# A change to a kernel

A Trainium2 kernel in raw Bass. Each change is traced through the code before it is run; then its result is given, and at the end why.

## The inputs

The reference program's inputs, by name, type and shape:

~~~text
L0_attn_x: float32 [4, 1024, 512]
L0_attn_Wqkv: float32 [512, 1536]
L0_attn_bqkv: float32 [1536]
L0_attn_Wo: float32 [512, 512]
L0_attn_bo: float32 [512]
L0_ffn_gate_up_packed: int32 [2816, 64]
L0_ffn_gate_up_scales: float16 [4, 2816]
L0_ffn_down_packed: int32 [512, 176]
L0_ffn_down_scales: float16 [11, 512]
~~~

## The kernel

This version passes the check below. Parts that the changes do not touch are left out, as marked.

~~~python
from contextlib import ExitStack
import numpy as np
import concourse.bass as bass
from concourse import mybir
ALU = mybir.AluOpType
ACT = mybir.ActivationFunctionType
AX = mybir.AxisListType
F32 = mybir.dt.float32
F16 = mybir.dt.float16
I32 = mybir.dt.int32
U32 = mybir.dt.uint32
P = 128
HEADS, DH = 16, 32
LN_EPS, RMS_EPS = 1e-5, 1e-6
X_SCALE = 64.0
W_SCALE = 64.0
QK_SCALE = 16.0
V_SCALE = 64.0
P_LOG_SCALE = float(np.log(4096.0))
F_SCALE = 2.0
# ... lines 21 to 27 left out
    dist = np.where(u > a, -1e30, (u - a) * QK_SCALE * QK_SCALE).astype(np.float32)
    slope = (slopes / (QK_SCALE * QK_SCALE)).astype(np.float32)
    slope = np.append(slope, np.float32(0))
    slope = np.ascontiguousarray(np.broadcast_to(np.concatenate([slope, -slope]), (P, 2 * (HEADS + 1))))
# ... lines 32 to 64 left out
def gated_attention_ffn(nc, x, wqkv, bqkv, wo, bo, gu_packed, gu_scales, dn_packed, dn_scales,
                        dist_t, slope_t, col_t, ident_t, ident16_t, gates, out):
    B, S, D = x.shape
    KT = D // P
    TT = S // P
    F = gu_packed.shape[0] // 2
    FT = F // P
    GROUPS = HEADS * DH // P
    HPG = P // DH
    SUBS = TT // GROUPS
    FW = SUBS * P
    QK_SLOTS = 4
    PRE_SLOTS = QK_SLOTS + TT
# ... lines 78 to 89 left out
    SP = sum(SP_WIDTH)
# ... lines 91 to 115 left out
    with ExitStack() as ctx:
        def sb(name, shape, dt):
            return ctx.enter_context(nc.sbuf_tensor(name, shape, dt))
        def sem(name):
            return ctx.enter_context(nc.semaphore(name))
        wqkv_sb = sb("wqkv_sb", [P, 2, KT, 3 * D], F16)
        wo_sb = sb("wo_sb", [P, 2, KT, D], F16)
        wgu_sb = sb("wgu_sb", [P, 2, KT, 2 * F], F16)
        wdn_sb = sb("wdn_sb", [P, 2, FT, D], F16)
        xT = sb("xT", [P, 2, KT, S], F16)
        vals = sb("vals", [P, TT, HEADS * 2 * DH], F16)
        vals_v = vals[:, :, :].rearrange("p t (h c d) -> p t h c d", h=HEADS, c=2)
        xo = sb("xo", [P, TT, D], F32)
        QN, Q4, K4 = SP, SP + 2 * S, SP + 3 * S
        att = sb("att", [P, SP + 4 * S], F32)
        scores_of = [att[:, SP_AT[k % 4]:SP_AT[k % 4] + (i + 1) * P] for k, i in enumerate(TILE)]
        qk_nat = att[:, QN:Q4].bitcast(F16).rearrange("p (t c s) -> p t c s", t=2, c=2)
        q4 = att[:, Q4:K4].bitcast(F16).rearrange("p (n s) -> p n s", n=2)
        k4 = att[:, K4:K4 + S].bitcast(F16).rearrange("p (n s) -> p n s", n=2)
        x_buf = att[:, 0:TT * D].rearrange("p (t d) -> p t d", t=TT)
        xr = att[:, Q4:Q4 + 4 * D].rearrange("p (n d) -> p n d", n=4)
        hT = sb("hT", [P, 2, FT, FW], F16)
# ... lines 138 to 146 stand in the diff
        slope = sb("slope", [P, 2 * (HEADS + 1)], F32)
        slope_v = slope[:, :].rearrange("p (c h) -> p c h", c=2)
        gslope = sb("gslope", [P, 2, HPG + 1], F32)
        col = sb("col", [P, 16], F32)
        colb = sb("colb", [P, 8], F32)
        stats = sb("stats", [P, TT, 6], F32)
# ... lines 153 to 155 left out
        neghalf = sb("neghalf", [P, TT], F32)
# ... lines 157 to 160 left out
        ssq = sb("ssq", [P, SUBS], F32)
        rbase = sb("rbase", [P, SUBS], F32)
        rr = sb("rr", [P, SUBS], F32)
        longs = ctx.enter_context(nc.psum_tensor("longs", [P, 1024], F32))
        shorts = ctx.enter_context(nc.psum_tensor("shorts", [P, 512], F32))
        pt = [ctx.enter_context(nc.psum_tensor(f"pt{i}", [P, 512], F32)) for i in range(2)]
# ... lines 167 to 176 stand in the diff
        base_done = sem("base_done")
        rstd_done = sem("rstd_done")
        xn_done = sem("xn_done")
        slot_full = sem("slot_full")
# ... lines 181 to 216 left out
        block = ctx.enter_context(nc.Block())
# ... lines 218 to 222 left out
        def _(sp):
            def load_tokens(b):
                sp.dma_start(x_buf[:, :, :], x_t[:, bass.ds(b * TT, TT), :]).then_inc(x_in, 16)
            def stack_head(b, g, j):
                if j == 0:
                    hold(sp, "sp", qk_lo, (b * GROUPS + g) * 4 + (4 + C))
                hold(sp, "sp", slot_full, b * SB + g * STEPS + (PRE_SLOTS + (j - 1) * TT + C))
                rows = slice(DH * j, DH * j + DH)
                for quarter in range(4):
                    place = slice(DH * quarter, DH * quarter + DH)
                    sp.dma_start(q4[place, j % 2, :], qk_nat[rows, 0, quarter // 2, :]).then_inc(q4_in[j % 2], 16)
                    sp.dma_start(k4[place, j % 2, :], qk_nat[rows, 1, quarter % 2, :]).then_inc(q4_in[j % 2], 16)
            def store_gates(b, g, q):
                hold(sp, "sp", g_done, (b * GROUPS + g) * SUBS + (q + 1 + C))
                sp.dma_start(gates[bass.ds((b * TT + g * SUBS + q) * P, P), :], gst[:, :]).then_inc(g_out, 16)
            def row(b, last):
                hold(sp, "sp", out_free, b * TT + C)
                for j in range(HPG):
                    stack_head(b, 0, j)
                with sp.Fori(0, GROUPS - 1) as g:
                    stack_head(b, g + 1, 0)
                    store_gates(b, g, 0)
                    stack_head(b, g + 1, 1)
                    store_gates(b, g, 1)
                    stack_head(b, g + 1, 2)
                    stack_head(b, g + 1, 3)
                store_gates(b, GROUPS - 1, 0)
                hold(sp, "sp", slot_full, b * SB + (PRE_SLOTS + GROUPS * STEPS + C))
                hold(sp, "sp", unit_full, b * UB + (TT + GROUPS * G_UNITS + C))
                if not last:
                    load_tokens(b + 1)
                store_gates(b, GROUPS - 1, 1)
                hold(sp, "sp", g_out, b * (TT * 16) + (TT * 16 + 16))
                for n in range(TT):
                    sp.wait_ge(out_free, b * TT + (n - 3 + C))
# ... lines 258 to 264 stand in the diff
            sp.wait_ge(g_out, B * TT * 16 + 16)
            sp.wait_ge(out_free, B * TT + C)
        @block.gpsimd
        def _(pool):
            for s in (nm_done, o_norm, h_lo, rstd_done, rr_done, res, out_free):
                pool.sem_inc(s, C)
            def token_scales(b):
                pool.wait_ge(base_done, b + (1 + C))
                nc.gpsimd.tensor_tensor(rstd[:, :], base[:, :], neghalf[:, :], ALU.pow).then_inc(rstd_done, 1)
            def exponent_bias(gs, s, neg_slope):
                hold(pool, "pool", slot_free, gs + (s + 1 + C))
                nc.gpsimd.tensor_scalar(nm[:, s % 4:s % 4 + 1], mx[:, s % 4:s % 4 + 1], neg_slope, P_LOG_SCALE,
                                        ALU.mult, ALU.add).then_inc(nm_done, 1)
            def group(b, g, prev, more):
                gs = pool.snap(b * SB + g * STEPS + PRE_SLOTS)
                it = pool.snap(b * GROUPS + g)
                for s in range(STEPS + (0 if more else 3)):
# ... lines 282 to 285 left out
                    if kind == "ffn":
                        pool.wait_ge(h_hi, it * FT + (i + 1 + C))
                        nc.gpsimd.tensor_tensor(hT[:, 1, i, :], th[:, i % 2 * FW:(i % 2 + 1) * FW], hT[:, 0, i, :],
                                                ALU.subtract).then_inc(h_lo, 1)
# ... lines 290 to 294 left out
                    if s > TT and s % TT == 1 or prev and s == 1:
# ... lines 296 to 298 left out
                        nc.gpsimd.tensor_tensor(xo[:, :, bass.ds((g * HPG + j) * DH, DH)], ored[:, :, :],
                                                rsum[:, :].unsqueeze(2).broadcast_to([P, TT, DH]),
                                                ALU.mult).then_inc(o_norm, 1)
# ... lines 302 to 304 left out
            def row(b, last):
                exponent_bias(pool.snap(b * SB + PRE_SLOTS), 0, slope_v[:, 1, 0:1])
                pool.wait_ge(res, b * TT + C)
                group(b, 0, False, True)
                with pool.Fori(1, GROUPS - 1) as g:
                    group(b, g, True, True)
                group(b, GROUPS - 1, True, False)
                for n in range(TT):
                    if n == 4 and not last:
                        token_scales(b + 1)
                    pool.wait_ge(fin, b * 2 * TT + (2 * n + 2 + C))
                    nc.gpsimd.tensor_tensor(xr[:, n % 4, :], gr[:, n % 4, :], xr[:, n % 4, :], ALU.add).then_inc(res, 1)
                    pool.wait_ge(res, b * TT + (n + 1 + C))
                    pool.dma_start(out_rows[bass.ds(b * S + n * P, P), :], xr[:, n % 4, :]).then_inc(out_done[n % 2], 16)
                    if n >= 1:
# ... lines 320 to 325 stand in the diff
        @block.tensor
        def _(pe):
            for s in (slot_full, unit_full, unit_used, work_full):
                pe.sem_inc(s, C)
            def fill_transposes(u0, u, source, blocks):
                pe.wait_ge(unit_lo, u0 + (u - 1 + C))
                for i in range(blocks):
                    mm = nc.tensor.transpose(pt[u % 2][:, i * P:(i + 1) * P], source(i), ident[:, :])
                mm.then_inc(unit_full, 1)
            def products(dst, pairs, part=0, parts=1):
                terms = [(l[a], r[c]) for l, r in pairs for a, c in ((0, 0), (0, 1), (1, 0))]
                n = len(terms)
                for i in range(part * n // parts, (part + 1) * n // parts):
                    mm = nc.tensor.matmul(dst, *terms[i], start=(i == 0), stop=(i == n - 1))
                return mm
# ... lines 341 to 343 left out
            def scores(gs, it, s):
# ... lines 345 to 350 left out
                for c in range(0, width, 512):
                    e = min(c + 512, width)
                    mm = nc.tensor.matmul((shorts, longs)[s % 2][:, c:e], q4[:, j % 2, i * P:(i + 1) * P],
                                          k4[:, j % 2, c:e], start=True, stop=True)
                mm.then_inc(slot_full, 1)
            def group(b, g, prev, more):
# ... lines 357 to 365 left out
                def times_values(s):
# ... lines 367 to 370 left out
                    for n, u in enumerate(units_of(s)):
                        pe.wait_ge(unit_lo, gu + (u + 1 + C))
                        for q in range(min(4, i + 1 - 4 * n)):
                            t = 4 * n + q
                            for c in range(2):
                                mm = nc.tensor.matmul(
# ... lines 377 to 379 left out
                        mm.then_inc(unit_used, 1)
                def piece(n, kind, i, part, parts):
# ... lines 382 to 384 left out
                    if kind == "ffn":
                        c0 = part * F + i * P
                        mm = products(bank[:, part * FW:(part + 1) * FW], [
                            ([wgu_sb[:, c, k, c0:c0 + P] for c in range(2)],
                             [xT[:, c, k, bass.ds(g * FW, FW)] for c in range(2)]) for k in range(KT)])
                    elif kind == "y":
                        if part == 0 and i == 0:
                            pe.wait_ge(h_lo, it * FT + (FT + C))
                        mm = products(bank[:, :], [
                            ([hT[:, c, k, i * P:(i + 1) * P] for c in range(2)],
                             [wdn_sb[:, c, k, :] for c in range(2)]) for k in range(FT)], part, parts)
                    else:
                        mm = products(bank[:, :], qk_pairs(g + 1, i // 2, i % 2), part, parts)
                    if part == parts - 1:
                        mm.then_inc(work_full, 1)
                n = 0
                for s in range(STEPS if more else STEPS + 2):
# ... lines 402 to 407 left out
                        scores(gs, it, s + 2)
                    for kind, i, part, parts in PLAN[more][s]:
                        piece(n, kind, i, part, parts)
# ... lines 411 to 417 stand in the diff
                    pe.wait_ge(xn_done, b * TT + (t + 1 + C))
                    fill_transposes(un, t, lambda i: x_buf[:, t, i * P:(i + 1) * P], KT)
                pe.wait_ge(unit_lo, un + (TT + C))
                for r in range(PRE_SLOTS):
                    pe.wait_ge(slot_free, sl + (max(r - 2, 0) + C))
                    if r < QK_SLOTS:
                        mm = products(three[r % 3], qk_pairs(0, r // 2, r % 2))
                    else:
                        t = r - QK_SLOTS
                        mm = products(three[r % 3], [
# ... lines 428 to 433 stand in the diff
                for s in range(2):
                    scores(sl + PRE_SLOTS, b * GROUPS, s)
                hold(pe, "pe", slot_free, sl + (PRE_SLOTS + C))
                group(b, 0, False, True)
                with pe.Fori(1, GROUPS - 1) as g:
                    group(b, g, True, True)
                group(b, GROUPS - 1, True, False)
                def turn_output(n):
                    if n == 0:
                        pe.wait_ge(o_norm, b * HEADS + (HEADS + C))
                    fill_transposes(un, TT + GROUPS * G_UNITS + n, lambda i: xo[:, n, i * P:(i + 1) * P], KT)
                turn_output(0)
                for n in range(TT):
                    if n + 1 < TT:
                        turn_output(n + 1)
                    pe.wait_ge(slot_free, sl + (PRE_SLOTS + GROUPS * STEPS + max(n - 2, 0) + C))
                    pe.wait_ge(unit_lo, un + (TT + GROUPS * G_UNITS + n + 1 + C))
                    products(three[n % 3], [
                        ([pt_sb[:, n % 4, c, k * P:(k + 1) * P] for c in range(2)],
# ... lines 453 to 459 stand in the diff
        @block.scalar
        def _(act):
            for s in (unit_hi, v_hi, qk_f32, qk_hi, exp_done, th_done, h_hi, ss_done):
                act.sem_inc(s, C)
            def unit_to_hi(u0, u, dst, width, rows):
# ... lines 465 to 468 left out
                nc.scalar.copy(dst, src).then_inc(unit_hi, 1)
            def qk_in_f32(it, g, n, src, full, value):
# ... lines 471 to 473 left out
                nc.scalar.activation(tf[:, :], src, ACT.Identity, bias=colb[:, bass.ds(g + 4 * t, 1)],
                                     scale=col[:, bass.ds(g + 4 * t, 1)]).then_inc(qk_f32, 1)
            def qk_to_hi(it, n):
                act.wait_ge(qk_f32, it * 4 + (n + 1 + C))
                nc.scalar.copy(qk_nat[:, n // 2, 0, n % 2 * 512:(n % 2 + 1) * 512], tf[:, :]).then_inc(qk_hi, 1)
            def group(b, g, prev, more):
# ... lines 480 to 491 left out
                def first_read(n, kind, i):
                    bank = work[BANK[n]]
                    if kind == "ffn":
# ... lines 495 to 499 left out
                        nc.scalar.activation(th[:, i % 2 * FW:(i % 2 + 1) * FW], bank[:, 0:FW], ACT.Tanh,
                                             scale=0.5 / (X_SCALE * F_SCALE)).then_inc(th_done, 1)
                    elif kind == "y":
                        act.wait_ge(work_full, gw + (n + 1 + C))
                        if i == 0:
                            act.wait_ge(h_lo, it * FT + (FT + C))
# ... lines 506 to 514 left out
                def second_read(n, kind, i):
                    if kind == "ffn":
                        act.wait_ge(work_free, gw + (n + 1 + C))
                        nc.scalar.copy(hT[:, 0, i, :], th[:, i % 2 * FW:(i % 2 + 1) * FW]).then_inc(h_hi, 1)
                    elif kind == "y":
                        act.wait_ge(ss_done, it * SUBS + (i + 1 + C))
                        act.wait_ge(rr_done, it * SUBS + (i + 1 + C))
                        nc.scalar.activation(th[:, :], work[BANK[n]][:, :], ACT.Tanh,
                                             scale=rr[:, i % SUBS:i % SUBS + 1]).then_inc(th_done, 1)
                    else:
                        qk_to_hi(it + 1, i)
                for s in range(STEPS if more else STEPS + 3):
# ... lines 527 to 529 left out
                    if (prev or s >= 1) and s <= STEPS:
                        for n, u in enumerate(units_of(s - 1)):
                            w = min(4, TILE[(s - 1) % TT] + 1 - 4 * n) * P
                            act.wait_ge(unit_used, it * G_UNITS + (u - 3 + C))
                            unit_to_hi(gu, u, pt_sb[:, u % 4, 0, 0:w], w, 0)
                    if s < STEPS:
# ... lines 536 to 542 stand in the diff
                    unit_to_hi(un, t, xT[:, 0, :, t * P:(t + 1) * P], KT * P, KT)
                act.wait_ge(fin, b * 2 * TT + C)
                act.wait_ge(res, b * TT + C)
# ... lines 546 to 556 stand in the diff
                with act.Fori(1, GROUPS - 1) as g:
                    group(b, g, True, True)
                group(b, GROUPS - 1, True, False)
                for n in range(TT):
# ... lines 561 to 567 stand in the diff
        @block.vector
        def _(dve):
            for s in (bn_done, mv_done, base_done, xn_done, slot_free, unit_lo, work_free, qk_lo, gslope_done,
                      o_read, rsum_done, ga_done, rb_done, g_done, fin):
                dve.sem_inc(s, C)
            def unit_to_lo(u0, u, dst, hi, width, rows):
# ... lines 574 to 577 left out
                nc.vector.tensor_tensor(dst, src, hi, ALU.subtract).then_inc(unit_lo, 1)
            def qk_to_lo(it, n):
# ... lines 580 to 582 left out
                nc.vector.tensor_tensor(qk_nat[:, t, 1, cols], tf[:, :], qk_nat[:, t, 0, cols],
                                        ALU.subtract).then_inc(qk_lo, 1)
# ... lines 585 to 592 left out
            def group(b, g, prev, more):
# ... lines 594 to 631 left out
                def last_read(n, kind, i):
                    if kind == "y":
# ... lines 634 to 638 left out
                        nc.vector.tensor_scalar(gst[:, :], th[:, :], rr[:, i % SUBS:i % SUBS + 1], None,
                                                ALU.mult).then_inc(g_done, 1)
# ... lines 641 to 659 left out
            def token_stats(b, t):
                nc.vector.bn_stats(stats[:, t, :], x_buf[:, t, :]).then_inc(bn_done, 1)
            def token_base(b):
                bt = dve.snap(b * TT)
                for t in range(TT):
                    hold(dve, "dve", bn_done, bt + (t + 1 + C))
                    nc.vector.bn_aggr(mv[:, t, :], stats[:, t, :]).then_inc(mv_done, 1)
                dve.wait_ge(mv_done, bt + (TT + C))
                nc.vector.tensor_scalar(base[:, :], mv[:, :, 1], X_SCALE ** -2, LN_EPS * X_SCALE ** -2,
                                        ALU.mult, ALU.add).then_inc(base_done, 1)
            def normalise(b, t):
                if t == 0:
# ... lines 672 to 678 stand in the diff
                    unit_to_lo(un, t, xT[:, 1, :, t * P:(t + 1) * P], xT[:, 0, :, t * P:(t + 1) * P], KT * P, KT)
                for n in range(QK_SLOTS):
# ... lines 681 to 686 stand in the diff
                    nc.vector.scalar_tensor_tensor(
# ... lines 688 to 693 stand in the diff
                sl = dve.snap(b * SB)
                bt = dve.snap(b * TT)
                group(b, 0, False, True)
                with dve.Fori(1, GROUPS - 1) as g:
                    group(b, g, True, True)
                group(b, GROUPS - 1, True, False)
                def combine(m):
                    dve.wait_ge(slot_full, sl + (PRE_SLOTS + GROUPS * STEPS + m + 1 + C))
                    dve.wait_ge(fin, bt * 2 + (2 * m + C))
                    nc.vector.scalar_tensor_tensor(out=tf[:, :], in0=three[m % 3],
                                                   scalar=1.0 / (V_SCALE * W_SCALE), in1=bo_sb[:, :],
                                                   op0=ALU.mult, op1=ALU.add).then_inc(fin, 1)
# ... lines 706 to 708 left out
                    nc.vector.tensor_tensor(gr[:, m % 4, :], tf[:, :], gr[:, m % 4, :], ALU.mult).then_inc(fin, 1)
                for n in range(TT):
                    unit_to_lo(un, TT + GROUPS * G_UNITS + n, pt_sb[:, n % 4, 1, :], pt_sb[:, n % 4, 0, :], 512, 0)
                    if not last:
                        if n == 0:
                            dve.wait_ge(x_in, b * 16 + 32)
# ... lines 715 to 717 left out
                        if n == TT // 2:
                            token_base(b + 1)
                    if n >= 1:
                        combine(n - 1)
                    if not last and n > TT // 2:
                        for t in range((n - 5) * TT // 3, (n - 4) * TT // 3):
                            normalise(b + 1, t)
# ... lines 725 to 870 stand in the diff
                nc.vector.tensor_scalar(scl[:, s0:s0 + DN_T * ng].rearrange("p (t g) -> p t g", t=DN_T),
                                        pd[:, :, g0:g0 + ng], unit, None, ALU.mult).then_inc(scl_done, 1)
# ... lines 873 to 930 stand in the diff
    import concourse.bacc as bacc
    from concourse.bass_utils import run_bass_kernel_spmd
    nc = bacc.Bacc("TRN2", target_bir_lowering=False, num_devices=1)
    arrays = {name: np.ascontiguousarray(inputs[name]) for name in _INS}
    arrays |= {f"const_{k}": v for k, v in shape_constants(arrays["L0_attn_x"].shape[1]).items()}
    args = [nc.dram_tensor(f"in_{k}", a.shape, mybir.dt.from_np(a.dtype), kind="ExternalInput").ap()
# ... lines 937 to 942 left out
~~~

## The check

Each version is built for the chip and then run in the instruction-level simulator with its race detector on. The run must end, and the outputs must be finite and agree with the reference within bounds. A version can fail by a data race, a semaphore race, a deadlock, NaN or inf, wrong values, a read of memory that it has not written, or a refusal by the build. The simulator fills memory that was never written with NaN and refuses most reads of bytes that still belong to an earlier tile. The race detector takes semaphore waits and drains, with what follows from them, as order. Queue order serves between TensorE's matmuls and transposes, except in the row-tile case below; on another engine it does not order a compute instruction's write after an earlier compute instruction's read, whatever the distance. It also counts as data races, when nothing orders them, two engines on one PSUM bank and 32-partition quadrant, reads included; two matmuls from different row tiles of one tiling mode into one bank and quadrant; and two Pool instructions in which different Q7 cores both read or both write the same 16 partitions, the cores being counted from each operand's start partition. A wait on an engine's compute instruction covers its earlier compute instructions. Most reads of SBUF or PSUM bytes last written under another tensor's name are refused, padding included.

## Change 1, to the kernel above

~~~diff
--- before.py
+++ after.py
@@ -138,9 +138,10 @@
         gr = hT[:, :, :, :].rearrange("p c k t -> p (c k t)")[:, 0:8 * D].bitcast(F32).rearrange("p (n d) -> p n d", n=4)
         pt_sb = sb("pt_sb", [P, 4, 2, 512], F16)
         dist = sb("dist", [P, S], F32)
-        tf = sb("tf", [P, 512], F32)
-        th = sb("th", [P, 512], F32)
-        gst = sb("gst", [P, D], F32)
+        tmp = sb("tmp", [P, 3 * 512], F32)
+        tf = tmp[:, 0:512]
+        th = tmp[:, 512:1024]
+        gst = tmp[:, 1024:1536]
         bo_sb = sb("bo_sb", [P, D], F32)
         ored = sb("ored", [P, TT, DH], F32)
         ident = sb("ident", [P, P], F32)
@@ -167,10 +168,67 @@
         three = [shorts[:, :], longs[:, 0:512], longs[:, 512:1024]]
         ops = ctx.enter_context(nc.psum_tensor("ops", [P, TT * 2 * DH], F32))
         work = [ctx.enter_context(nc.psum_tensor(f"work{i}", [P, 512], F32)) for i in range(2)]
-        prepare_weights(nc, wqkv, bqkv, wo, bo, gu_packed, gu_scales, dn_packed, dn_scales,
-                        dist_t, slope_t, col_t, ident_t, ident16_t, wqkv_sb, wo_sb, wgu_sb, wdn_sb,
-                        xo, vals, xT, att, hT, pt_sb, dist, slope, col, colb, ident, bo_sb, neghalf,
-                        [*three, work[1][:, :]], pt, work[0])
+        GU_T = 2 * FT
+        DN_T = D // P
+        WORDS = D // 8
+        DN_WORDS = F // 8
+        xo_f = xo[:, :, :].rearrange("p t d -> p (t d)")
+        wo_in = xo_f[:, 0:KT * D].rearrange("p (k d) -> p k d", k=KT)
+        gu_in = xo_f[:, KT * D:KT * D + GU_T * WORDS].bitcast(U32).rearrange("p (t w) -> p t w", t=GU_T)
+        signs = xo_f[:, 0:1024].bitcast(U32).rearrange("p (k w) -> p k w", k=4)
+        mags = [a.bitcast(U32).rearrange("p (k w) -> p k w", k=4) for a in (xo_f[:, 1024:2048], dist[:, :])]
+        dn_in = tmp[:, 512:512 + DN_T * DN_WORDS].bitcast(U32).rearrange("p (t w) -> p t w", t=DN_T)
+        vals_f = vals[:, :, :].rearrange("p t n -> p (t n)").bitcast(F32)
+        xT_f = xT[:, :, :, :].rearrange("p c k t -> p (c k t)").bitcast(F32)
+        wqkv_in = [a[:, n * 3 * D:(n + 1) * 3 * D] for a in (vals_f, xT_f) for n in range(2)]
+        hT_f = hT[:, :, :, :].rearrange("p c k t -> p (c k t)").bitcast(F32)
+        wf = [pt_sb[:, :, :, :].rearrange("p a b c -> p (a b c)").bitcast(F32), hT_f[:, 0:2048]]
+        gus_in = hT_f[:, 0:GU_T * P // 2].bitcast(F16)[0:KT, :]
+        dns_in = hT_f[:, 1408:1408 + D // 2].bitcast(F16)[0:FT, :]
+        assert GU_T * P // 2 <= 1408 and 1408 + D // 2 <= 2048
+        batches = []
+        for t0 in range(0, GU_T, 4):
+            n = min(4, GU_T - t0)
+            batches.append((gu_in[:, t0:t0 + n, :], t0 * KT, n, KT,
+                            [[wgu_sb[:, c, g, t0 * P:(t0 + n) * P] for c in range(2)] for g in range(KT)]))
+        scale0 = GU_T * KT
+        for g0 in range(0, FT, 4):
+            ng = min(4, FT - g0)
+            batches.append((dn_in[:, :, g0 * 16:(g0 + ng) * 16], scale0, DN_T, ng,
+                            [[wdn_sb[:, c, g0 + g, :] for c in range(2)] for g in range(ng)]))
+            scale0 += DN_T * ng
+        scl = hT_f[:, 2048:2048 + scale0]
+        ident16 = hT_f[:, 2200:2208].bitcast(F16)[0:16, :]
+        bv_in = hT_f[:, 2210:2210 + KT]
+        bv_rows = hT_f[:, 2220:2220 + KT * P].bitcast(F16).rearrange("p (c k m) -> p c k m", c=2, k=KT)
+        banks = [work[0][:, :], work[1][:, :], ops[:, :]]
+        first_of = [sum(x[3] for x in batches[:k]) for k in range(len(batches) + 1)]
+        def decoding_beside(r, decode, finish):
+            if r + 3 < len(batches):
+                decode(r + 3)
+            if r + 1 < len(batches):
+                finish(r + 1)
+        w_in = [sem(f"w_in{k}") for k in range(KT)]
+        wo_loaded = sem("wo_loaded")
+        gu_loaded = sem("gu_loaded")
+        dn_loaded = sem("dn_loaded")
+        scales_in = sem("scales_in")
+        ident_in = sem("ident_in")
+        small_in = sem("small_in")
+        dist_in = sem("dist_in")
+        split_hi = sem("split_hi")
+        split_lo = sem("split_lo")
+        scales_t = sem("scales_t")
+        bias_done = sem("bias_done")
+        bv_done = sem("bv_done")
+        bv_wo = sem("bv_wo")
+        scl_done = sem("scl_done")
+        bits = sem("bits")
+        codes = sem("codes")
+        wf_done = sem("wf_done")
+        bank_full = sem("bank_full")
+        bank_hi = sem("bank_hi")
+        bank_lo = sem("bank_lo")
         x_in = sem("x_in")
         bn_done = sem("bn_done")
         mv_done = sem("mv_done")
@@ -258,7 +316,15 @@
                     sp.dma_start(xr[:, n % 4, :], x_rows[bass.ds(b * S + n * P, P), :]).then_inc(xr_in[n % 4], 16)
                     sp.dma_start(gr[:, n % 4, :], gates[bass.ds(b * S + n * P, P), :]).then_inc(xr_in[n % 4], 16)
             sp.sem_inc(g_out, 16)
+            sp.dma_start(gu_in, gu_packed.bitcast(U32).rearrange("(t p) w -> p t w", p=P)).then_inc(gu_loaded, 16)
             load_tokens(0)
+            for k in range(KT):
+                sp.dma_start(wqkv_in[k], wqkv[k * P:(k + 1) * P, :]).then_inc(w_in[k], 16)
+            sp.dma_start(wo_in, wo.rearrange("(k p) d -> p k d", p=P)).then_inc(wo_loaded, 16)
+            sp.dma_start(dn_in, dn_packed.bitcast(U32).rearrange("(t p) w -> p t w", p=P)).then_inc(dn_loaded, 16)
+            sp.wait_ge(wf_done, 4 * (len(batches) // 2 * 2))
+            sp.dma_start(dist[:, :], dist_t).then_inc(dist_in, 16)
+            sp.wait_ge(dist_in, 16)
             with sp.Fori(0, B - 1) as b:
                 row(b, False)
             row(B - 1, True)
@@ -320,6 +386,17 @@
                         stored(b, n - 1)
                 stored(b, TT - 1)
             token_scales(0)
+            for k, (_, s0, no, ng, _) in enumerate(batches):
+                pool.wait_ge(codes, k + 1)
+                if k >= 2:
+                    pool.wait_ge(bank_full, first_of[k - 1])
+                blocks = no * ng
+                for q in range(4):
+                    nc.gpsimd.tensor_tensor(
+                        wf[k % 2][:, 0:blocks * P].rearrange("p (b w e) -> p b w e", b=blocks, e=8)[:, :, :, q::4],
+                        mags[k % 2][:, q, 0:blocks * 16].bitcast(F16).rearrange("p (b w e) -> p b w e", b=blocks, e=2),
+                        scl[:, s0:s0 + blocks].unsqueeze(2).unsqueeze(3).broadcast_to([P, blocks, 16, 2]),
+                        ALU.mult).then_inc(wf_done, 1)
             with pool.Fori(0, B - 1) as b:
                 row(b, False)
             row(B - 1, True)
@@ -411,7 +488,7 @@
                         n += part == parts - 1
                     if late:
                         times_values(s - 2)
-            def prepare(b):
+            def prepare(b, beside=None):
                 sl = pe.snap(b * SB)
                 un = pe.snap(b * UB)
                 for t in range(TT):
@@ -428,6 +505,8 @@
                             ([xT[:, c, k, t * P:(t + 1) * P] for c in range(2)],
                              [wqkv_sb[:, c, k, 2 * D:3 * D] for c in range(2)]) for k in range(KT)])
                     mm.then_inc(slot_full, 1)
+                    if beside:
+                        beside(r)
             def row(b, last):
                 sl = pe.snap(b * SB)
                 un = pe.snap(b * UB)
@@ -453,7 +532,34 @@
                          [wo_sb[:, c, k, :] for c in range(2)]) for k in range(KT)]).then_inc(slot_full, 1)
                 if not last:
                     prepare(b + 1)
-            prepare(0)
+            def transpose_batch(k):
+                _, _, no, ng, _ = batches[k]
+                pe.wait_ge(wf_done, 4 * (k + 1))
+                for g in range(ng):
+                    n = first_of[k] + g
+                    if n >= 3:
+                        pe.wait_ge(bank_lo, n - 2)
+                    for i in range(no):
+                        a = (i * ng + g) * P
+                        mm = nc.tensor.transpose(banks[n % 3][:, i * P:(i + 1) * P], wf[k % 2][:, a:a + P], ident[:, :])
+                    mm.then_inc(bank_full, 1)
+            pe.wait_ge(scales_in, 16 * 3)
+            pg = work[0][:, :].bitcast(F16)
+            for t in range(GU_T):
+                nc.tensor.transpose(pg[:, t * KT:(t + 1) * KT], gus_in[:, t * P:(t + 1) * P], ident16[0:KT, 0:KT])
+            pd = work[1][:, :].bitcast(F16)
+            for t in range(DN_T):
+                mm = nc.tensor.transpose(pd[:, t * 16:t * 16 + FT], dns_in[:, t * P:(t + 1) * P], ident16[0:FT, 0:FT])
+            mm.then_inc(scales_t, 1)
+            pe.wait_ge(ident_in, 16)
+            transpose_batch(0)
+            pe.wait_ge(split_lo, 1 + KT)
+            prepare(0, lambda r: decoding_beside(r, lambda k: None, transpose_batch))
+            pe.wait_ge(bv_done, 2)
+            pe.wait_ge(bank_lo, first_of[-1])
+            products(ops[:, :], [([bv_rows[:, a, k, :] for a in range(2)], [wo_sb[:, c, k, :] for c in range(2)])
+                                 for k in range(KT)]).then_inc(bv_wo, 1)
+            pe.wait_ge(bias_done, 2)
             with pe.Fori(0, B - 1) as b:
                 row(b, False)
             row(B - 1, True)
@@ -536,7 +642,7 @@
                         exponent(s)
                     if fill:
                         second_read(*fill)
-            def prepare(b):
+            def prepare(b, beside=None):
                 un = act.snap(b * UB)
                 sl = act.snap(b * SB)
                 for t in range(TT):
@@ -546,11 +652,15 @@
                 for n in range(QK_SLOTS):
                     qk_in_f32(b * GROUPS, 0, n, three[n % 3], slot_full, sl + (n + 1 + C))
                     qk_to_hi(b * GROUPS, n)
+                    if beside:
+                        beside(n)
                 for t in range(TT):
                     r = QK_SLOTS + t
                     act.wait_ge(slot_full, sl + (r + 1 + C))
                     nc.scalar.activation(vals_v[:, t, :, 0, :], three[r % 3].rearrange("p (h d) -> p h d", h=HEADS),
                                          ACT.Copy, scale=V_SCALE / (X_SCALE * W_SCALE)).then_inc(v_hi, 1)
+                    if beside:
+                        beside(r)
             def row(b, last):
                 un = act.snap(b * UB)
                 group(b, 0, False, True)
@@ -561,7 +671,32 @@
                     unit_to_hi(un, TT + GROUPS * G_UNITS + n, pt_sb[:, n % 4, 0, :], 512, 0)
                 if not last:
                     prepare(b + 1)
-            prepare(0)
+            act.dma_start(gus_in, gu_scales).then_inc(scales_in, 16)
+            act.dma_start(dns_in, dn_scales).then_inc(scales_in, 16)
+            act.dma_start(ident16, ident16_t[0:16, 0:16]).then_inc(scales_in, 16)
+            act.dma_start(ident[:, :], ident_t).then_inc(ident_in, 16)
+            act.dma_start(slope[:, :], slope_t).then_inc(small_in, 16)
+            act.dma_start(col[:, :], col_t).then_inc(small_in, 16)
+            with nc.allow_non_contiguous_dma(reason="1024 biases, once"):
+                act.dma_start(colb[:, :], bqkv[0:2 * D].rearrange("(t p) -> p t", p=P)).then_inc(small_in, 16)
+                act.dma_start(bv_in, bqkv[2 * D:3 * D].rearrange("(t p) -> p t", p=P)).then_inc(small_in, 16)
+            act.dma_start(bo_sb[:, :], bo.partition_broadcast(P)).then_inc(small_in, 16)
+            def split(source, hi, loaded):
+                act.wait_ge(loaded, 16)
+                nc.scalar.activation(hi, source, ACT.Copy, scale=W_SCALE).then_inc(split_hi, 1)
+            def batch_to_hi(k):
+                _, _, no, ng, dst = batches[k]
+                for g in range(ng):
+                    n = first_of[k] + g
+                    act.wait_ge(bank_full, n + 1)
+                    nc.scalar.copy(dst[g][0], banks[n % 3][:, 0:no * P]).then_inc(bank_hi, 1)
+            for k in range(KT):
+                split(wqkv_in[k], wqkv_sb[:, 0, k, :], w_in[k])
+            split(wo_in, wo_sb[:, 0, :, :], wo_loaded)
+            batch_to_hi(0)
+            act.wait_ge(split_lo, 1 + KT)
+            act.wait_ge(bias_done, 1)
+            prepare(0, lambda r: decoding_beside(r, lambda k: None, batch_to_hi))
             with act.Fori(0, B - 1) as b:
                 row(b, False)
             row(B - 1, True)
@@ -672,7 +807,7 @@
                     dve.wait_ge(rstd_done, b + (1 + C))
                 nc.vector.tensor_scalar(x_buf[:, t, :], x_buf[:, t, :], mv[:, t, 0:1], rstd[:, t:t + 1],
                                         ALU.subtract, ALU.mult).then_inc(xn_done, 1)
-            def prepare(b):
+            def prepare(b, beside=None):
                 un = dve.snap(b * UB)
                 sl = dve.snap(b * SB)
                 for t in range(TT):
@@ -681,6 +816,8 @@
                     dve.wait_ge(qk_f32, b * GROUPS * 4 + (n + 1 + C))
                     dve.sem_inc(slot_free, 1)
                     qk_to_lo(b * GROUPS, n)
+                    if beside:
+                        beside(n)
                 for t in range(TT):
                     r = QK_SLOTS + t
                     dve.wait_ge(v_hi, b * TT + (t + 1 + C))
@@ -688,6 +825,10 @@
                         out=vals_v[:, t, :, 1, :], in0=three[r % 3].rearrange("p (h d) -> p h d", h=HEADS),
                         scalar=V_SCALE / (X_SCALE * W_SCALE), in1=vals_v[:, t, :, 0, :],
                         op0=ALU.mult, op1=ALU.subtract).then_inc(slot_free, 1)
+                    if beside:
+                        beside(r)
+                if beside:
+                    dve.wait_ge(dist_in, 16)
                 masked_max(sl + PRE_SLOTS, un + TT, 0)
             def row(b, last):
                 un = dve.snap(b * UB)
@@ -725,146 +866,39 @@
                 combine(TT - 1)
                 if not last:
                     prepare(b + 1)
-            dve.wait_ge(x_in, 16)
-            for t in range(TT):
-                token_stats(0, t)
-            token_base(0)
-            for t in range(TT):
-                normalise(0, t)
-            prepare(0)
-            with dve.Fori(0, B - 1) as b:
-                row(b, False)
-            row(B - 1, True)
-def prepare_weights(nc, wqkv, bqkv, wo, bo, gu_packed, gu_scales, dn_packed, dn_scales,
-                    dist_t, slope_t, col_t, ident_t, ident16_t, wqkv_sb, wo_sb, wgu_sb, wdn_sb,
-                    xo, vals, xT, att, hT, pt_sb, dist, slope, col, colb, ident, bo_sb, neghalf,
-                    banks, pt, work):
-    D = wo.shape[0]
-    KT = D // P
-    GU_T = gu_packed.shape[0] // P
-    FT = GU_T // 2
-    WORDS = D // 8
-    DN_T = D // P
-    DN_WORDS = dn_packed.shape[1]
-    xo_f = xo[:, :, :].rearrange("p t d -> p (t d)")
-    wo_in = xo_f[:, 0:KT * D].rearrange("p (k d) -> p k d", k=KT)
-    gu_in = xo_f[:, KT * D:KT * D + GU_T * WORDS].bitcast(U32).rearrange("p (t w) -> p t w", t=GU_T)
-    vals_f = vals[:, :, :].rearrange("p t n -> p (t n)").bitcast(F32)
-    xT_f = xT[:, :, :, :].rearrange("p c k t -> p (c k t)").bitcast(F32)
-    wqkv_in = [a[:, n * 3 * D:(n + 1) * 3 * D] for a in (vals_f, xT_f) for n in range(2)]
-    att_f = att[:, :]
-    dn_in = att_f[:, 0:DN_T * DN_WORDS].bitcast(U32).rearrange("p (t w) -> p t w", t=DN_T)
-    o = DN_T * DN_WORDS
-    mags = att_f[:, o:o + 1024].bitcast(U32).rearrange("p (k w) -> p k w", k=4)
-    signs = att_f[:, o + 1024:o + 2048].bitcast(U32).rearrange("p (k w) -> p k w", k=4)
-    wf = att_f[:, o + 2048:o + 4096]
-    gus_in = pt_sb[:, :, :, :].rearrange("p a b c -> p (a b c)")[0:KT, 0:GU_T * P]
-    batches = []
-    for t0 in range(0, GU_T, 4):
-        n = min(4, GU_T - t0)
-        batches.append((gu_in[:, t0:t0 + n, :], t0 * KT, n, KT,
-                        [[wgu_sb[:, c, g, t0 * P:(t0 + n) * P] for c in range(2)] for g in range(KT)]))
-    scale0 = GU_T * KT
-    for g0 in range(0, FT, 4):
-        ng = min(4, FT - g0)
-        batches.append((dn_in[:, :, g0 * 16:(g0 + ng) * 16], scale0, DN_T, ng,
-                        [[wdn_sb[:, c, g0 + g, :] for c in range(2)] for g in range(ng)]))
-        scale0 += DN_T * ng
-    with ExitStack() as ctx:
-        def sem(name):
-            return ctx.enter_context(nc.semaphore(name))
-        hT_f = hT[:, :, :, :].rearrange("p c k t -> p (c k t)")
-        scl = hT_f[:, 0:2 * scale0].bitcast(F32)
-        dns = hT_f[:, 2 * scale0:2 * scale0 + D]
-        dns_in = dns[0:FT, :]
-        bv_in = att_f[:, o + 4096:o + 4096 + KT]
-        bv_rows = att_f[:, o + 4112:o + 4112 + KT * P].bitcast(F16).rearrange("p (c k m) -> p c k m", c=2, k=KT)
-        ident16 = hT_f[0:16, 2 * scale0 + D:2 * scale0 + D + 16]
-        w_in = [sem(f"w_in{k}") for k in range(KT)]
-        wo_loaded = sem("wo_loaded")
-        gu_loaded = sem("gu_loaded")
-        small_in = sem("small_in")
-        split_hi = sem("split_hi")
-        split_lo = sem("split_lo")
-        scales_t = sem("scales_t")
-        bias_done = sem("bias_done")
-        bv_done = sem("bv_done")
-        bv_wo = sem("bv_wo")
-        scl_done = sem("scl_done")
-        bits = sem("bits")
-        codes = sem("codes")
-        wf_done = sem("wf_done")
-        bank_full = sem("bank_full")
-        bank_hi = sem("bank_hi")
-        bank_lo = sem("bank_lo")
-        block = ctx.enter_context(nc.Block())
-        @block.sync
-        def _(sp):
-            sp.dma_start(gu_in, gu_packed.bitcast(U32).rearrange("(t p) w -> p t w", p=P)).then_inc(gu_loaded, 16)
-            sp.dma_start(dn_in, dn_packed.bitcast(U32).rearrange("(t p) w -> p t w", p=P)).then_inc(gu_loaded, 16)
-            sp.dma_start(gus_in, gu_scales).then_inc(gu_loaded, 16)
-            sp.dma_start(dns_in, dn_scales).then_inc(gu_loaded, 16)
-            sp.dma_start(ident16[:, :], ident16_t[0:16, 0:16]).then_inc(gu_loaded, 16)
-            sp.dma_start(ident[:, :], ident_t).then_inc(gu_loaded, 16)
-            for k in range(KT):
-                sp.dma_start(wqkv_in[k], wqkv[k * P:(k + 1) * P, :]).then_inc(w_in[k], 16)
-            sp.dma_start(wo_in, wo.rearrange("(k p) d -> p k d", p=P)).then_inc(wo_loaded, 16)
-            sp.dma_start(dist[:, :], dist_t).then_inc(small_in, 16)
-            sp.dma_start(slope[:, :], slope_t).then_inc(small_in, 16)
-            sp.dma_start(col[:, :], col_t).then_inc(small_in, 16)
-            with nc.allow_non_contiguous_dma(reason="1024 biases, once"):
-                sp.dma_start(colb[:, :], bqkv[0:2 * D].rearrange("(t p) -> p t", p=P)).then_inc(small_in, 16)
-                sp.dma_start(bv_in, bqkv[2 * D:3 * D].rearrange("(t p) -> p t", p=P)).then_inc(small_in, 16)
-            sp.dma_start(bo_sb[:, :], bo.partition_broadcast(P)).then_inc(small_in, 16)
-            sp.wait_ge(small_in, 16 * 6)
-        @block.tensor
-        def _(pe):
-            pe.wait_ge(gu_loaded, 16 * 6)
-            pg = pt[0][:, :].bitcast(F16)
-            for t in range(GU_T):
-                nc.tensor.transpose(pg[:, t * KT:(t + 1) * KT], gus_in[:, t * P:(t + 1) * P], ident16[0:KT, 0:KT])
-            pd = pt[1][:, :].bitcast(F16)
-            for t in range(DN_T):
-                mm = nc.tensor.transpose(pd[:, t * 16:t * 16 + FT], dns_in[:, t * P:(t + 1) * P], ident16[0:FT, 0:FT])
-            mm.then_inc(scales_t, 1)
-            pe.wait_ge(bv_done, 2)
-            terms = [(bv_rows[:, a, k, :], wo_sb[:, c, k, :]) for k in range(KT) for a, c in ((0, 0), (0, 1), (1, 0))]
-            for i, (l, r) in enumerate(terms):
-                mm = nc.tensor.matmul(work[:, :], l, r, start=(i == 0), stop=(i == len(terms) - 1))
-            mm.then_inc(bv_wo, 1)
-            n = 0
-            for k, (_, _, no, ng, _) in enumerate(batches):
-                pe.wait_ge(wf_done, 4 * (k + 1))
+            def decode(k):
+                words, _, no, ng, _ = batches[k]
+                nw = no * ng * 16
+                m = mags[k % 2]
+                if k >= 1:
+                    dve.wait_ge(codes, k)
+                if k >= 2:
+                    dve.wait_ge(wf_done, 4 * (k - 1))
+                for q in range(4):
+                    for dst, bit, mask in ((m, 9 - 4 * q, 0x0E000E00), (signs, 12 - 4 * q, 0x80008000)):
+                        op = ALU.logical_shift_left if bit >= 0 else ALU.logical_shift_right
+                        nc.vector.tensor_scalar(dst[:, q, 0:nw].rearrange("p (t w) -> p t w", t=no), words,
+                                                abs(bit), mask, op, ALU.bitwise_and).then_inc(bits, 1)
+                dve.wait_ge(bits, 8 * (k + 1))
+                nc.vector.tensor_tensor(m[:, :, 0:nw], m[:, :, 0:nw], signs[:, :, 0:nw],
+                                        ALU.bitwise_or).then_inc(codes, 1)
+            def batch_to_lo(k):
+                _, _, no, ng, dst = batches[k]
                 for g in range(ng):
-                    if n >= 4:
-                        pe.wait_ge(bank_lo, n - 3)
-                    for i in range(no):
-                        a = (i * ng + g) * P
-                        mm = nc.tensor.transpose(banks[n % 4][:, i * P:(i + 1) * P], wf[:, a:a + P], ident[:, :])
-                    mm.then_inc(bank_full, 1)
-                    n += 1
-        @block.scalar
-        def _(act):
-            def split(source, hi, loaded):
-                act.wait_ge(loaded, 16)
-                nc.scalar.activation(hi, source, ACT.Copy, scale=W_SCALE).then_inc(split_hi, 1)
-            split(wo_in, wo_sb[:, 0, :, :], wo_loaded)
-            for k in range(KT):
-                split(wqkv_in[k], wqkv_sb[:, 0, k, :], w_in[k])
-            n = 0
-            for _, _, no, ng, dst in batches:
-                for g in range(ng):
-                    act.wait_ge(bank_full, n + 1)
-                    nc.scalar.copy(dst[g][0], banks[n % 4][:, 0:no * P]).then_inc(bank_hi, 1)
-                    n += 1
-        @block.vector
-        def _(dve):
+                    n = first_of[k] + g
+                    dve.wait_ge(bank_hi, n + 1)
+                    nc.vector.tensor_tensor(dst[g][1], banks[n % 3][:, 0:no * P], dst[g][0],
+                                            ALU.subtract).then_inc(bank_lo, 1)
+            def split(n, source, hi, lo):
+                dve.wait_ge(split_hi, n + 1)
+                nc.vector.scalar_tensor_tensor(out=lo, in0=source, scalar=W_SCALE, in1=hi, op0=ALU.mult,
+                                               op1=ALU.subtract).then_inc(split_lo, 1)
             nc.vector.memset(neghalf[:, :], -0.5)
             unit = F_SCALE * 2.0 ** 14
             dve.wait_ge(scales_t, 1)
-            nc.vector.tensor_scalar(scl[:, 0:GU_T * KT], pt[0][:, :].bitcast(F16)[:, 0:GU_T * KT], unit, None,
+            nc.vector.tensor_scalar(scl[:, 0:GU_T * KT], work[0][:, :].bitcast(F16)[:, 0:GU_T * KT], unit, None,
                                     ALU.mult).then_inc(scl_done, 1)
-            pd = pt[1][:, :].bitcast(F16)[:, 0:DN_T * 16].rearrange("p (t g) -> p t g", t=DN_T)
+            pd = work[1][:, :].bitcast(F16)[:, 0:DN_T * 16].rearrange("p (t g) -> p t g", t=DN_T)
             s0, parts = GU_T * KT, 1
             for g0 in range(0, FT, 4):
                 ng = min(4, FT - g0)
@@ -873,58 +907,36 @@
                 s0 += DN_T * ng
                 parts += 1
             dve.wait_ge(scl_done, parts)
-            def decode(k):
-                words, s0, no, ng, _ = batches[k]
-                nw = no * ng * 16
-                if k >= 1:
-                    dve.wait_ge(wf_done, 4 * k)
-                for q in range(4):
-                    for dst, bit, mask in ((mags, 9 - 4 * q, 0x0E000E00), (signs, 12 - 4 * q, 0x80008000)):
-                        op = ALU.logical_shift_left if bit >= 0 else ALU.logical_shift_right
-                        nc.vector.tensor_scalar(dst[:, q, 0:nw].rearrange("p (t w) -> p t w", t=no), words,
-                                                abs(bit), mask, op, ALU.bitwise_and).then_inc(bits, 1)
-                dve.wait_ge(bits, 8 * (k + 1))
-                nc.vector.tensor_tensor(mags[:, :, 0:nw], mags[:, :, 0:nw], signs[:, :, 0:nw],
-                                        ALU.bitwise_or).then_inc(codes, 1)
-                dve.wait_ge(codes, k + 1)
-                blocks = no * ng
-                if k >= 1:
-                    dve.wait_ge(bank_full, sum(x[3] for x in batches[:k]))
-                for q in range(4):
-                    nc.vector.tensor_tensor(
-                        wf[:, 0:blocks * P].rearrange("p (b w e) -> p b w e", b=blocks, e=8)[:, :, :, q::4],
-                        mags[:, q, 0:nw].bitcast(F16).rearrange("p (b w e) -> p b w e", b=blocks, e=2),
-                        scl[:, s0:s0 + blocks].unsqueeze(2).unsqueeze(3).broadcast_to([P, blocks, 16, 2]),
-                        ALU.mult).then_inc(wf_done, 1)
-            def lows(k):
-                n = sum(x[3] for x in batches[:k])
-                _, _, no, ng, dst = batches[k]
-                for g in range(ng):
-                    dve.wait_ge(bank_hi, n + 1)
-                    nc.vector.tensor_tensor(dst[g][1], banks[n % 4][:, 0:no * P], dst[g][0],
-                                            ALU.subtract).then_inc(bank_lo, 1)
-                    n += 1
-            def split(k, source, hi, lo):
-                dve.wait_ge(split_hi, k + 1)
-                nc.vector.scalar_tensor_tensor(out=lo, in0=source, scalar=W_SCALE, in1=hi, op0=ALU.mult,
-                                               op1=ALU.subtract).then_inc(split_lo, 1)
-            split(0, wo_in, wo_sb[:, 0, :, :], wo_sb[:, 1, :, :])
-            dve.wait_ge(small_in, 16 * 6)
+            dve.wait_ge(x_in, 16)
+            for t in range(TT):
+                token_stats(0, t)
+            token_base(0)
+            for t in range(TT):
+                normalise(0, t)
+            for k in range(KT):
+                split(k, wqkv_in[k], wqkv_sb[:, 0, k, :], wqkv_sb[:, 1, k, :])
+            split(KT, wo_in, wo_sb[:, 0, :, :], wo_sb[:, 1, :, :])
+            dve.wait_ge(small_in, 16 * 5)
+            nc.vector.tensor_tensor(colb[:, :], colb[:, :], col[:, 8:16], ALU.mult).then_inc(bias_done, 1)
             rows = bv_in.unsqueeze(2).broadcast_to([P, KT, P])
             nc.vector.tensor_scalar(bv_rows[:, 0, :, :], rows, V_SCALE, None, ALU.mult).then_inc(bv_done, 1)
             dve.wait_ge(bv_done, 1)
             nc.vector.scalar_tensor_tensor(out=bv_rows[:, 1, :, :], in0=rows, scalar=V_SCALE, in1=bv_rows[:, 0, :, :],
                                            op0=ALU.mult, op1=ALU.subtract).then_inc(bv_done, 1)
-            for k in range(len(batches)):
-                decode(k)
-                if k < KT:
-                    split(k + 1, wqkv_in[k], wqkv_sb[:, 0, k, :], wqkv_sb[:, 1, k, :])
-                lows(k)
-            nc.vector.tensor_tensor(colb[:, :], colb[:, :], col[:, 8:16], ALU.mult).then_inc(bias_done, 1)
+            dve.wait_ge(gu_loaded, 16)
+            dve.wait_ge(dn_loaded, 16)
+            dve.wait_ge(split_lo, 1 + KT)
+            decode(0)
+            decode(1)
+            batch_to_lo(0)
+            decode(2)
+            prepare(0, lambda r: decoding_beside(r, decode, batch_to_lo))
             dve.wait_ge(bv_wo, 1)
-            nc.vector.scalar_tensor_tensor(out=bo_sb[:, :], in0=work[:, :], scalar=1.0 / (V_SCALE * W_SCALE),
+            nc.vector.scalar_tensor_tensor(out=bo_sb[:, :], in0=ops[:, :], scalar=1.0 / (V_SCALE * W_SCALE),
                                            in1=bo_sb[:, :], op0=ALU.mult, op1=ALU.add).then_inc(bias_done, 1)
-            dve.wait_ge(bias_done, 2)
+            with dve.Fori(0, B - 1) as b:
+                row(b, False)
+            row(B - 1, True)
 _INS = ["L0_attn_x", "L0_attn_Wqkv", "L0_attn_bqkv", "L0_attn_Wo", "L0_attn_bo", "L0_ffn_gate_up_packed",
         "L0_ffn_gate_up_scales", "L0_ffn_down_packed", "L0_ffn_down_scales"]
 def kernel(**inputs):
~~~

### Trace

1. Hunks in order.
- tf, th and gst become views of one tensor `tmp` [P, 1536] F32.
- `prepare_weights` goes. Its views are recast: staging in xo, dist, `tmp`, vals, xT, pt_sb and hT; banks work[0], work[1], ops; its semaphores join the main list, with new ones such as dn_loaded, scales_in, ident_in and dist_in.
- SP: the loads, then a wait on wf_done before the dist load.
- Pool: the `wf` multiplies move here from VectorE.
- PE: `beside` in prepare; scale transposes, batch transposes and the bias product into ops, then `pe.wait_ge(bias_done, 2)`.
- ACT: small loads, splits, `batch_to_hi`, `beside`.
- DVE: `beside` in prepare, a dist_in wait before masked_max, decode, lows, and the bo_sb update after prepare.

2. Sizes. D = 512, KT = 4. Two gate stores per group give SUBS = 2, TT = 8, S = 1024, FW = 256. The assert gives GU_T at most 22; bv_rows ending at 2732 must fit hT_f = FT*256, so FT = 11. scl ends at 2048+132 = 2180, below ident16 at 2200. gu_in is xo_f 2048 to 3456 of 4096. dn_in is `tmp` 512 to 1216, clear of tf at 0 to 512. Batches: six gate-up (4,4,4,4,4,2) and three down (4,4,3), so 9. Each batch has at most 16 blocks: 256 words per q and 2048 floats of wf. All fit; tmp equals the three tensors it replaces.

3. Is staging overwritten too early? signs and mags[0] cover wo_in. DVE has `dve.wait_ge(split_lo, 1 + KT)` before decode(0), and every split_lo follows its ACT split. ACT also waits for split_lo 5 before prepare writes xT and vals over wqkv_in. wf[1] covers gus_in and dns_in: Pool's batch 1 needs codes 2, after DVE's scl reads, after scales_t, hence after the PE reads. Closed.

4. Are mags and wf reused safely? decode(2) waits wf_done 4, batch 0 complete; decode(8) waits 28, batches 0 to 6 complete. signs is guarded by `dve.wait_ge(codes, k)`. Pool's batch 2 waits bank_full first_of[1] = 4, batch 0's transposes finished; batch 8 waits first_of[7]. The dist load waits `4 * (len(batches) // 2 * 2)` = 32, so batch 7, the last user of mags[1] = dist, is done. Closed.

5. PSUM. The scale transposes write work[0] and work[1] as F16. Batch 0 writes these banks only after wf_done 4, which follows codes and the scl reads. Then n = 3 waits bank_lo 1, n = 4 waits 2, and so on: each bank is read by DVE before it is rewritten. ACT precedes DVE on a bank through bank_hi. Prepare uses pt, shorts and longs, other banks. The Pool operands are all SBUF, as the Trainium skill's PSUM page requires, since GpSimd cannot reach PSUM. Closed.

6. Does the interleaving stall within prepare? At r = 0, DVE runs decode(3), which waits wf_done 8 (Pool batch 1, which needs only codes 2), then batch_to_lo(1), which needs ACT after PE's transpose_batch(1). PE reaches that after pre-slot 0. At r = 5, decode(8) waits wf_done 28; Pool batch 6 needs bank_full first_of[5], batches 0 to 4, which PE transposed by r = 3. At r = 7, finish(8) is the last. PE's slot_free waits lag by two, so DVE finishes them. Prepare's twelve slots complete.

7. What follows prepare(0) on each queue? PE:
`pe.wait_ge(bv_done, 2)`, `pe.wait_ge(bank_lo, first_of[-1])`, the bias product with `.then_inc(bv_wo, 1)`, `pe.wait_ge(bias_done, 2)`, then row(0).
bv_done is 2 from before DVE's prepare, and bank_lo reaches its total at r = 7. PE issues the product and then waits for bias_done 2. bias_done is 1 from the colb multiply. The second increment is DVE's bo_sb instruction, placed after `prepare(0, ...)` and `dve.wait_ge(bv_wo, 1)`.

8. Can DVE leave prepare(0)? Its tail is `dve.wait_ge(dist_in, 16)` and then `masked_max(sl + PRE_SLOTS, un + TT, 0)`. dist_in comes, by step 4. Question: does masked_max(…, 0) need a score PE has not issued? Its body is left out. The printed parts fix its role: Pool's `exponent_bias(pool.snap(b * SB + PRE_SLOTS), 0, ...)` waits slot_free gs+1 and reads mx column 0, and the dist table must be present. So it takes the masked maximum of step 0's scores. Those are produced by PE `scores(gs, it, 0)` into shorts, ending in `mm.then_inc(slot_full, 1)`. The value it must wait for is slot_full = sl + PRE_SLOTS + 1 + C = 13 + C.

9. Who makes slot_full 13 + C? Prepare gives 12 increments (QK_SLOTS 4 + TT 8). The thirteenth is the first `scores(sl + PRE_SLOTS, b * GROUPS, s)`, printed in PE's row, not in its prepare. For b = 0 that row is behind `pe.wait_ge(bias_done, 2)`. The cycle: DVE masked_max waits for scores(0); PE scores(0) waits for bias_done 2; bias_done 2 waits for DVE to get past masked_max. Could another engine raise bias_done? Only the colb and bo_sb instructions on DVE do. Could SP or ACT raise slot_full by work? Only PE does beyond the initial C. The cycle stays open to no other engine.

10. Does the old kernel avoid it? There bias_done lay in a separate earlier block, before any prepare, and PE's `prepare(0)` ran straight into row, so scores met masked_max. A later `prepare(b + 1)` has no bias_done wait between it and the next row. Only the new startup has the cycle.

11. neghalf has no increment of its own, but the later base_done wait by Pool covers it. bv_rows at hT_f 2220 to 2732 lies beyond wf[1], and that part of hT is rewritten by Pool only after h_hi, and so after work_full, which follows PE's bias product. The scale semaphores sum three DMAs and are waited at the full 48, which agrees with the Trainium skill's rule that only the full count shows the data landed. No race appears in what is printed.

12. Weighing. Staging, banks and batch handshakes close. The startup order does not: PE's wait for bias_done 2 stands before the scores that DVE's masked_max needs, and DVE's increment stands after masked_max. This holds on every schedule; the only unseen piece is the exact wait inside masked_max, which the slot protocol makes nearly certain. The forecast is that the run stops, with PE and DVE waiting on each other.

Verdict before the run: it deadlocks (chance of passing: 5 in 100).

### Result

The version deadlocked.

~~~text
DeadlockException: Deadlock detected!
simulate(): machine quiescent with 5 timeline(s) still parked — deadlock:
  Core 0: DVE waits for PE, PE waits for DVE.
  The program has branches, so an instruction said to be still to come may never run.
  Core 0: DVE is stuck at I-15162 (EventSemaphore, just before kernel.py:725): slot_full (Sem130) is 28 and must be >= 29. PE I-2587 (Matmult, kernel.py:430) would add 1, but comes 4 instructions after I-2571, where PE is stuck; 219 more instructions would add to it.
  Core 0: PE is stuck at I-2571 (RegisterMove, just after kernel.py:416): bias_done (Sem114) is 1 and must be >= 2. DVE I-15165 (TensorScalarPtr, kernel.py:935) would add 1, but comes 3 instructions after I-15162, where DVE is stuck.
  Core 0: ACT is stuck at I-18776 (FusedRegOps, just before kernel.py:595): gslope_done (Sem144) is 16 and must be >= 17. DVE I-15181 (TensorCopy, kernel.py:736) would add 1, but comes 8 instructions after I-15162, where DVE is stuck; 5 more instructions would add to it.
  Core 0: SP is stuck at I-112 (EventSemaphore, just before kernel.py:291): slot_full (Sem130) is 28 and must be >= 36. PE I-2587 (Matmult, kernel.py:430) would add 1, but comes 4 instructions after I-2571, where PE is stuck; 219 more instructions would add to it.
  Core 0: PL is stuck at I-631 (EventSemaphore, just before kernel.py:342): slot_free (Sem131) is 28 and must be >= 29. DVE I-18860 (ISA, kernel.py:725) would add 1, but comes 2 instructions after I-15162, where DVE is stuck; 219 more instructions would add to it.
~~~

## Trying a fix

Steps 7 to 9 found it: slot_full 28 is prepare's twelve plus C = 16, the missing 29 is the first score's, and bias_done stays 1 because the bo_sb update follows masked_max. That update must come before masked_max; PE's wait still protects ops and bo_sb.

~~~diff
--- before.py
+++ after.py
@@ -829,4 +829,7 @@
                         beside(r)
                 if beside:
+                    dve.wait_ge(bv_wo, 1)
+                    nc.vector.scalar_tensor_tensor(out=bo_sb[:, :], in0=ops[:, :], scalar=1.0 / (V_SCALE * W_SCALE),
+                                                   in1=bo_sb[:, :], op0=ALU.mult, op1=ALU.add).then_inc(bias_done, 1)
                     dve.wait_ge(dist_in, 16)
                 masked_max(sl + PRE_SLOTS, un + TT, 0)
@@ -932,7 +935,4 @@
             decode(2)
             prepare(0, lambda r: decoding_beside(r, decode, batch_to_lo))
-            dve.wait_ge(bv_wo, 1)
-            nc.vector.scalar_tensor_tensor(out=bo_sb[:, :], in0=ops[:, :], scalar=1.0 / (V_SCALE * W_SCALE),
-                                           in1=bo_sb[:, :], op0=ALU.mult, op1=ALU.add).then_inc(bias_done, 1)
             with dve.Fori(0, B - 1) as b:
                 row(b, False)
~~~

After its last value slot DVE has supplied all slot_free and bank_lo counts that PE's product needs, so bv_wo arrives without masked_max. The update raises bias_done to 2, PE issues the scores, and masked_max can run. PE's wait still orders the ops read before reuse, and combine reads bo_sb behind PE's later slot_full. Counts are unchanged. The remaining risk is a race in the main rows that the deadlock hid. Chance of passing: 85 in 100.

The patched version passed the check.

The pass confirms that the cycle is gone, and it is a cure. The patched version was not run on a chip. C = 16 is inferred from the message, since its definition is left out. "That update must come before masked_max" is too strong: PE's `bias_done` wait could instead stand in `row` after the two `scores` calls, which do not write `ops` (not run). The patch keeps every wait, and only the update's place changes.

## Why change 1 failed

The rule comes from the code and the message: a wait whose only remaining increments come after another wait that depends on it never ends. The old kernel finished its bias in an earlier block, before either queue reached `prepare(0)`. On a chip the semaphore waits are the same, and the Trainium skill's page on debugging hangs lists unsatisfiable waits as a cause, so it would hang too (not run).

The trace in hindsight. The forecast was right, and for the real cause. Steps 7 to 9 decided it, and they hold.

Step 8 rested on the left-out body of `masked_max`. The result settles that doubt, since DVE is stuck on `slot_full` just past the `dist_in` wait. It also supports step 6, that the startup's interleaved batches drain, because PE got past `bank_lo` to `bias_done`, and step 4's expected arrival of `dist_in`. The patched version passed, so the deadlock hid no second fault that the check finds.

To carry over. When a separate set-up block is merged into the main queues, list for each engine what follows its last set-up wait, and check that no increment another engine waits for stands after work that needs, directly or through a third engine, what the waiting engine issues only after that wait.
